# A change to a kernel

A Trainium2 kernel in raw Bass. Each change is traced through the code before it is run; then its result is given, and at the end why.

## The inputs

The reference program's inputs, by name, type and shape:

~~~text
x: float32 [64, 128, 256]
ctx_1024: float32 [64, 128, 256]
mask_BxS2_ik0: int32 [64, 128]
g_xattn: float32 [1]
g_ffn: float32 [1]
L0_xattn_Wq: float32 [256, 256]
L0_xattn_bq: float32 [256]
L0_xattn_Wk: float32 [256, 256]
L0_xattn_bk: float32 [256]
L0_xattn_Wv: float32 [256, 256]
L0_xattn_bv: float32 [256]
L0_ffn_Wg: float32 [8, 256]
L0_ffn_W1: float32 [8, 512, 256]
L0_ffn_W2: float32 [8, 256, 512]
L0_ffn_W3: float32 [8, 512, 256]
~~~

## The kernel

This version passes the check below. Parts that the changes do not touch are left out, as marked.

~~~python
from contextlib import ExitStack
import numpy as np
import concourse.bass as bass
from concourse import mybir
F32 = mybir.dt.float32
BF16 = mybir.dt.bfloat16
FP16 = mybir.dt.float16
F32R = mybir.dt.float32r
I32 = mybir.dt.int32
U32 = mybir.dt.uint32
ALU = mybir.AluOpType
ACT = mybir.ActivationFunctionType
AX_X = mybir.AxisListType.X
P = 128
D = 256
# ... lines 16 to 19 left out
KD = D // P
VW = 32
# ... lines 22 to 24 left out
E = 8
F = 512
ROW = D + E
# ... lines 28 to 30 left out
A_K, B_K = RG - 1, RG
# ... lines 32 to 35 left out
DVE_CUTS, ACT_CUTS = 3, 3
CUTS = DVE_CUTS + ACT_CUTS
# ... lines 38 to 44 left out
R_AT, ST_AT = P, 2 * P
# ... lines 46 to 53 left out
    def times(self, n, more=0):
        return self.k * (8 * n) + (self.s * n + more)
    def turn(self, ring, n, more=0):
# ... lines 57 to 74 left out
    def times(self, n, more=0):
        return self.k * (2 * n) + (self.p * n + more)
    def turn(self, n, more=0):
# ... lines 78 to 84 left out
def wait(eng, sem, value):
    if value > 0:
        eng.wait_ge(sem, value)
class Chain:
    def __init__(self, eng, sem, base=0):
        self.eng, self.sem, self.base, self.n = eng, sem, base, 0
# ... lines 91 to 94 left out
def attention(nc, ctx, w, x, ctx_t, mask, g_x, wq, bq, wk, bk, wv, bv, wg_t, out, rows, scores_t,
# ... lines 96 to 99 left out
    def sb(name, shape, dt=F32):
        return ctx.enter_context(nc.sbuf_tensor(name, shape, dt))
    def sem(name):
        return ctx.enter_context(nc.semaphore(name))
    def bank(name, dt=F32):
        return ctx.enter_context(nc.psum_tensor(name, [P, 512], dt))
    ident = w["ident"]
    w_raw = [sb(f"w_raw_{i}", [P, KD, D]) for i in "kqv"]
    w_hi = [sb(f"w_hi_{i}", [P, KD, D], F32R) for i in "kqv"]
    w_lo = [sb(f"w_lo_{i}", [P, KD, D], F32R) for i in "kqv"]
# ... lines 110 to 141 left out
    row = [w["xg"][1][:, GB * p:GB * (p + 1), :] for p in range(2)]
# ... lines 143 to 149 left out
    ends, own_ends, same, same_act = w["ends"], sb("own_ends", [P, 2]), w["same"], w["same_act"]
# ... lines 151 to 210 left out
    with nc.Block() as block:
        @block.sync
        def _(sp):
# ... lines 214 to 264 left out
            def store_x2(g):
                if g.ok:
                    sp.wait_ge(x2_done, g.times(4, 4))
                    sp.dma_start(out[bass.ds(g.tok, GT), :].rearrange("(t p) d -> p t d", p=P), x2[g.p][:]).then_inc(s_out[g.p], 16)
            def store_rows(g):
                if g.ok:
                    sp.wait_ge(st_out, g.times(1, 1))
                    sp.dma_start(rows[bass.ds(g.tok, GT), :].rearrange("(t p) d -> p t d", p=P), row[g.p]).then_inc(s_row[g.p], 16)
# ... lines 273 to 319 left out
        def _(pool):
            for p in range(2):
                pool.memset(k_st[p][:], 0.0).then_inc(s_ones, 1)
            pool.memset(ident[:], 0.0).then_inc(w["s_id"], 1)
            pool.wait_ge(w["s_id"], 1)
            pool.affine_select(out=ident[:], in_=ident[:], compare_op=ALU.not_equal, fill=1.0, base=0,
# ... lines 326 to 350 left out
            def context_lo(g):
                if g.ok:
                    wait(pool, f_done, g.times(8, -8))
                    for k in range(KD):
                        pool.wait_ge(ch_done, g.times(KD, k + 1))
                        pool.tensor_tensor(c_lo[g.p][:, k, :], c_t[:, k, :], c_hi[g.p][:, k, :].bitcast(F32), ALU.subtract).then_inc(cl_done, 1)
# ... lines 357 to 365 left out
            def search_consts():
                c = Chain(pool, s_turn)
                c.link(pool.memset(in_turn[:], 1.0))
                c.link(pool.affine_select(out=in_turn[:], in_=in_turn[:], compare_op=ALU.is_ge, fill=0.0, base=0,
                                          pattern=[[-E, GB]], channel_multiplier=1))
                c.link(pool.affine_select(out=in_turn[:], in_=in_turn[:], compare_op=ALU.is_ge, fill=0.0, base=E - 1,
                                          pattern=[[E, GB]], channel_multiplier=-1))
# ... lines 373 to 397 left out
        def _(act):
            def f_wait(g, u):
                act.wait_ge(f_done, g.times(8, f_place(g, u) + 1))
            def xn_t_out(g, k):
                if g.ok:
                    f_wait(g, k)
                    act.activation(xn_hi[:, k, :], f_bank(g, k)[:], ACT.Copy).then_inc(xh_done, 1)
            def weights_hi(i, ready):
                act.wait_ge(ready, 32)
                act.activation(w_hi[i][:], w_raw[i][:], ACT.Copy).then_inc(wh_done, 1)
            def context_hi(g):
                if g.ok:
                    act.wait_ge(s_c, g.times(16, 16))
                    wait(act, f_done, g.times(8, -8))
                    for k in range(KD):
                        act.activation(c_hi[g.p][:, k, :], c_t[:, k, :], ACT.Copy).then_inc(ch_done, 1)
# ... lines 414 to 433 left out
            def exp(b, q, ps=b_ps):
                if b.ok:
# ... lines 436 to 439 left out
                    act.activation(p_t[b.s % 2][:, 4 * r:4 * r + 4, :], ps[q % 2][:].rearrange("p (h s) -> p h s", s=P),
                                   ACT.Exp, scale=SCALE).then_inc(exp_done, 1)
            def negate(b):
                if b.ok:
                    act.wait_ge(mt_done, b.times(1, 1))
                    wait(act, s_m[b.s % 2], b.turn(2, 16))
                    act.activation(neg_m[b.s % 2][:], m_ps[0:HEADS, 0:P], ACT.Copy, scale=-1.0).then_inc(neg_done, 1)
            def pv_copy(b, ps=pv_ps):
                if b.ok:
                    act.wait_ge(pv_done, b.times(1, 1))
                    wait(act, ot_done, b.times(1, -1))
                    act.activation(o_t[b.s % 2][:], ps[:].rearrange("p (a s) -> p a s", s=P), ACT.Copy).then_inc(pv_out, 1)
# ... lines 452 to 458 left out
            def xt2_copy(g, k, ps=pv_ps):
                if g.ok:
                    act.wait_ge(xt2_done, g.times(2, k + 1))
                    wait(act, r_done, g.times(1))
                    act.activation(xn2_t[:, k, :], ps[:], ACT.Copy).then_inc(xt2_out, 1)
            def router_out(g):
                if g.ok:
                    act.wait_ge(r_done, g.times(1, 1))
                    act.activation(scores_of(g), m_ps[:, R_AT:R_AT + P], ACT.Copy).then_inc(r_out, 1)
# ... lines 468 to 523 left out
            def last_turned():
                act.wait_ge(xt_last, 1)
                act.wait_ge(r_done, NG - 1)
                act.activation(xn2_t[:, 0, :], pv_ps[:], ACT.Copy).then_inc(xo_act, 1)
# ... lines 528 to 549 left out
        def _(dve):
# ... lines 551 to 563 left out
            def weights_rest(i):
                dve.wait_ge(wh_done, i + 1)
                dve.tensor_tensor(w_lo[i][:], w_raw[i][:], w_hi[i][:].bitcast(F32), ALU.subtract).then_inc(wl_done, 1)
            def xn_rest(g, k):
                if g.ok:
                    dve.wait_ge(xh_done, g.times(2, k + 1))
                    dve.tensor_tensor(xn_lo[:, k, :], f_bank(g, k)[:], xn_hi[:, k, :].bitcast(F32), ALU.subtract).then_inc(f_free[k], 1)
# ... lines 571 to 600 left out
            def row_scores(g):
                if g.ok:
                    dve.wait_ge(st_done, g.times(1, 1))
                    dve.tensor_copy(row[g.p][:, :, D:ROW],
                                    m_ps[:, ST_AT:ST_AT + P].rearrange("p (t e) -> p t e", e=VW)[:, :, 0:E]).then_inc(st_out, 1)
            def score_ends(g):
                if g.ok:
                    dve.wait_ge(r_out, g.times(1, 1))
                    at = g.times(1)
                    for i, op in enumerate((ALU.max, ALU.min)):
                        dve.tensor_reduce(rm[:, i, at:at + 1], scores_of(g), AX_X, op, negate=(i == 1)).then_inc(rm_done, 1)
            def again():
                dve.wait_ge(w["s_id"], 2)
                dve.tensor_copy(expert_of[:].rearrange("p (n e) -> p n e", e=E),
                                ident[0:E, 0:E].unsqueeze(1).to_broadcast([E, CHUNKS, E])).then_inc(s_again, 1)
                dve.tensor_copy(row_of[:].rearrange("p (n e) -> p n e", e=VW),
                                ident[0:VW, 0:VW].unsqueeze(1).to_broadcast([VW, GB, VW])).then_inc(s_again, 1)
            def of_turns():
# ... lines 619 to 622 left out
                dve.tensor_scalar(off_expert[:], m_ps[:, R_AT:R_AT + P], 1.0, BIG, ALU.subtract, ALU.mult).then_inc(s_same, 1)
# ... lines 624 to 653 left out
            def divide(b, ps=o_ps):
# ... lines 655 to 657 left out
                o = ps[:].rearrange("p (h v) -> p h v", v=VW)
                wait(dve, ot_out, b.times(1))
                dve.reciprocal(rden[:], o[:, :, DH]).then_inc(rd_done, 1)
            def scale_out(b, ps=o_ps, to=o_n):
# ... lines 662 to 666 left out
                if to is o_n:
                    wait(dve, x2_done, b.times(1))
                o = ps[:].rearrange("p (h v) -> p h v", v=VW)
# ... lines 670 to 800 left out
        def _(pe):
            def front(g, u):
# ... lines 803 to 805 left out
                ps = f_bank(g, u)
# ... lines 807 to 813 left out
                if u < 2:
                    pe.wait_ge(s_xn, g.times(4, 4))
                    for t in range(GB):
                        mm = pe.transpose(ps[:, t * P:(t + 1) * P], xn[:, t, u * P:(u + 1) * P], ident[:])
                elif u < 6:
                    w_, hi, lo = (0, c_hi[g.p], c_lo[g.p]) if u < 4 else (1, xn_hi, xn_lo)
                    if first(g):
                        pe.wait_ge(wl_done, w_ + 1)
# ... lines 822 to 827 left out
                    cols = slice(i * P, (i + 1) * P)
                    passes_ = [(a, x_, k) for a, x_ in ((w_hi, hi), (w_lo, hi), (w_hi, lo)) for k in range(KD)]
                    for n, (a, x_, k) in enumerate(passes_):
                        mm = pe.matmul(ps[:], a[w_][:, k, cols], x_[:, k, :], start=(n == 0), stop=(n == len(passes_) - 1))
                else:
                    if first(g):
                        pe.wait_ge(wl_done, 3)
                    for t in range(2):
                        tok = slice((2 * (u - 6) + t) * P, (2 * (u - 6) + t + 1) * P)
                        passes_ = [(x_[g.p], a, k) for x_, a in ((c_hi, w_hi), (c_hi, w_lo), (c_lo, w_hi)) for k in range(KD)]
                        for n, (x_, a, k) in enumerate(passes_):
                            mm = pe.matmul(ps[:, t * D:(t + 1) * D], x_[:, k, tok], a[2][:, k, :], start=(n == 0), stop=(n == len(passes_) - 1))
                mm.then_inc(f_done, 1)
            def scores(b, x):
# ... lines 842 to 852 left out
                for t in range(TILES):
                    for i in range(2):
                        if b.ok:
                            r, tok = RG * (2 * x + i), slice(b.j * P, (b.j + 1) * P)
                            p = b.group.p
                            mm = pe.matmul(a_ps[i][:, t * P:(t + 1) * P], q_st[p][r:r + A_K, t, tok], k_st[p][r:r + A_K, t, tok],
                                           start=True, stop=True)
                            if t == TILES - 1:
                                mm.then_inc(a_done, 1)
                    for i in range(2):
                        if back.ok:
                            r, tok = RG * (2 * (1 - x) + i), slice(back.j * P, (back.j + 1) * P)
                            p = back.group.p
                            mm = pe.matmul(b_ps[i][:, t * P:(t + 1) * P], k_st[p][r:r + B_K, t, tok], q_st[p][r:r + B_K, t, tok],
                                           start=True, stop=True)
                            if t == TILES - 1:
                                mm.then_inc(b_done, 1)
            def values(b, q, back, ps=pv_ps):
                if not b.ok:
                    return
                if q == 0:
# ... lines 874 to 877 left out
                    if ps is pv_ps:
# ... lines 879 to 882 left out
                for i in range(4):
                    h = 4 * q + i
                    mm = pe.matmul(ps[VW * i:VW * (i + 1), q * P:(q + 1) * P], v_aug[b.group.p][:, b.j, h, :],
                                   p_t[b.s % 2][:, h, :], start=True, stop=True)
                if q == 3:
                    mm.then_inc(pv_done, 1)
# ... lines 889 to 892 left out
            def router(g, b):
                if g.ok:
# ... lines 895 to 897 left out
                    for k in range(KD):
                        for t in range(GB):
                            mm = pe.matmul(m_ps[VW * t:VW * (t + 1), R_AT:R_AT + P], wg_sb[:, k, :, :].rearrange("p u e -> p (u e)"), xn2_t[:, k, t * P:(t + 1) * P],
                                           start=(k == 0), stop=(k == KD - 1))
                    mm.then_inc(r_done, 1)
            def scores_back(g, b):
                if g.ok:
                    pe.wait_ge(r_out, g.times(1, 1))
                    m_free(b)
                    pe.transpose(m_ps[:, ST_AT:ST_AT + P], scores_of(g), ident[:]).then_inc(st_done, 1)
# ... lines 908 to 914 left out
            def spread_ends():
                pe.wait_ge(s_ends, 1)
                for i in range(2):
                    mm = pe.matmul(a_ps[0][:, i * P:(i + 1) * P], ends[:, i:i + 1].to_broadcast([P, P]), ident[:], start=True, stop=True)
                mm.then_inc(s_bcast, 1)
            def max_t(b):
                use, g = b.back(1), b.group.on(-3)
                if use.ok:
# ... lines 923 to 930 left out
                    pe.transpose(m_ps[0:HEADS, 0:P], m_sb[use.s % 2][:], ident[:]).then_inc(mt_done, 1)
            def out_back(use, ps=o_ps):
                if use.ok:
# ... lines 934 to 936 left out
                    for a in range(4):
                        mm = pe.transpose(ps[:, a * P:(a + 1) * P], o_t[use.s % 2][:, a, :], ident[:])
                    mm.then_inc(ot_done, 1)
            def xn2_back(g, k, b, ps=pv_ps):
                if g.ok:
                    if b is not None:
# ... lines 943 to 946 left out
                    for t in range(GB):
                        mm = pe.transpose(ps[:, t * P:(t + 1) * P], row[g.p][:, t, k * P:(k + 1) * P], ident[:])
                    mm.then_inc(xt2_done, 1)
            def last_scores(b, x):
# ... lines 951 to 954 left out
                ps, p, tok = (b_ps, a_ps)[x], b.group.p, slice(b.j * P, (b.j + 1) * P)
                for t in range(TILES):
                    for i in range(2):
                        r = RG * (2 * (1 - x) + i)
                        mm = pe.matmul(ps[i][:, t * P:(t + 1) * P], k_st[p][r:r + B_K, t, tok], q_st[p][r:r + B_K, t, tok],
                                       start=True, stop=True)
                        if t == TILES - 1:
                            mm.then_inc(b_done, 1)
            def last_back():
                pe.wait_ge(pv_out, NB - 1)
                pe.wait_ge(ot_out, NB - 1)
                for t in range(GB):
                    pe.wait_ge((n_act, n_dve)[t % 2], t // 2 + 1)
                    for k, ps in enumerate((pv_ps, o_ps)):
                        mm = pe.transpose(ps[:, t * P:(t + 1) * P], row[1][:, t, k * P:(k + 1) * P], ident[:])
                        if t == GB - 1:
                            mm.then_inc(xt_last, 1)
            def last_router():
                pe.wait_ge(r_out, NG - 1)
                for k in range(KD):
                    pe.wait_ge((xo_act, xo_dve)[k], 1)
                    for t in range(GB):
                        mm = pe.matmul(m_ps[VW * t:VW * (t + 1), R_AT:R_AT + P], wg_sb[:, k, :, :].rearrange("p u e -> p (u e)"), xn2_t[:, k, t * P:(t + 1) * P],
                                       start=(k == 0), stop=(k == KD - 1))
                mm.then_inc(r_done, 1)
# ... lines 980 to 1035 left out
            spread_ends()
            xn2_back(group(NG - 2), 0, None, b_ps[1])
            xn2_back(group(NG - 2), 1, None, a_ps[1])
            router(group(NG - 2), edge)
            last_back()
            last_router()
# ... lines 1042 to 1050 stand in the diff
    ST = CAP // P
    T = n_tok // P
    TP = 2 * T
    EP = E // 2
    NG = n_tok // GT
# ... lines 1056 to 1061 stand in the diff
    def sb(name, shape, dt=F32):
        return ctx.enter_context(nc.sbuf_tensor(name, shape, dt))
    def sem(name):
        return ctx.enter_context(nc.semaphore(name))
    sc, rm, xg, ident = w["sc"], w["rm"], w["xg"], w["ident"]
    scores_all = xg[0][:].rearrange("p a b -> p (a b)")[:, 0:NG * P]
    late = range(NG - 2, NG)
    ts = sb("ts", [TP, EP, P])
    same, same_act, ends, steps, nth, low, cuts = (w["same"], w["same_act"], w["ends"], w["steps"], w["nth"], w["low"], w["cuts"])
    neg_top, top_all = sb("neg_top", [P, E]), sb("top_all", [P, E])
# ... lines 1072 to 1086 left out
    before, tile_diff, from_last = sb("before", [TP, TP], FP16), sb("tile_diff", [TP, TP], FP16), sb("from_last", [TP, TP], FP16)
# ... lines 1088 to 1091 left out
    pos = sb("pos", [P, E * ST])
    idx = [sb(f"idx{p}", [P, ST], U32) for p in range(2)]
# ... lines 1094 to 1099 left out
    x_hi = [sb(f"x_hi{p}", [P, KD, CAP], F32R) for p in range(2)]
    x_lo = [sb(f"x_lo{p}", [P, KD, CAP], F32R) for p in range(2)]
    w_hi = [[sb(f"w{i}_hi{p}", [P, KD, F], F32R) for i in (1, 3)] + [sb(f"w2_hi{p}", [P, FT, D], F32R)] for p in range(2)]
    w_lo = [[sb(f"w{i}_lo{p}", [P, KD, F], F32R) for i in (1, 3)] + [sb(f"w2_lo{p}", [P, FT, D], F32R)] for p in range(2)]
    raw_s, e_s, sum_s, inv = sb("raw_s", [P, ST]), sb("e_s", [P, ST]), sb("sum_s", [P, 1]), sb("inv", [P, 1])
    weight = [sb(f"weight{p}", [P, ST]) for p in range(2)]
    act_h = [sb(f"act_h{i}", [P, SPAN]) for i in range(4)]
    hid_hi = [sb(f"hid_hi{i}", [P, FT, SPAN], F32R) for i in range(HT)]
    hid_lo = [sb(f"hid_lo{i}", [P, FT, SPAN], F32R) for i in range(HT)]
    y = [sb(f"y_{i}", [P, D]) for i in range(ST)]
    banks = [ctx.enter_context(nc.psum_tensor(f"bank{i}", [P, 512], F32)) for i in range(8)]
# ... lines 1111 to 1125 stand in the diff
    s_low, s_base, s_top = w["s_low"], sem("s_base"), w["s_top"]
    s_out, s_pair, s_th_ps, s_th = sem("s_bracket"), sem("s_pair"), sem("s_th_ps"), sem("s_th")
    s_above, s_tied, s_place, s_left = sem("s_above"), sem("s_tied"), sem("s_place"), sem("s_left")
    s_taken, s_chosen, s_count, s_start, s_begun = sem("s_taken"), sem("s_chosen"), sem("s_count"), sem("s_start"), sem("s_begun")
    s_pick, s_pos, s_idx, s_idx_add = sem("s_pick"), sem("s_pos"), sem("s_idx"), sem("s_idx_add")
    s_g, s_gf, s_one = sem("s_g3"), sem("s_gf"), sem("s_one3")
    s_w = [sem(f"s_w{p}") for p in range(2)]
    s_xg = [[sem(f"s_xg{p}_{h}") for h in range(HT)] for p in range(2)]
    w_hi_done, w_lo_done, x_hi_done = sem("w_hi_done"), sem("w_lo_done"), sem("x_hi_done")
    t_done, t_out = sem("t_done"), sem("t_out")
    s_raw, s_es, z_done, s_inv, s_wt = sem("s_raw"), sem("s_es"), sem("z_done"), sem("s_inv"), sem("s_wt")
    h1_done, h3_done, silu_done, gate_done = sem("h1_done"), sem("h3_done"), sem("silu_done"), sem("gate_done")
# ... lines 1138 to 1140 left out
    def sync(sp):
        def load(e):
            if e < E:
                wait(sp, w_lo_done, 3 * (e - 1))
                for dst, src in zip(raw_w[e % 2], (w1_t, w3_t, w2_t)):
                    sp.dma_start(dst[:], src.rearrange("e (k p) n -> p e k n", p=P)[:, e]).then_inc(s_w[e % 2], 16)
        for t in range(GB):
            sp.dma_start(scores_t[E * t:E * (t + 1), :], scores_all[VW * t:VW * t + E, :]).then_inc(w["s_scr"], 16)
        load(0)
        sp.dma_start(gf_raw[:], g_f.rearrange("(a n) -> a n", a=1).to_broadcast([P, 1])).then_inc(s_g, 16)
        for i, g in enumerate(late):
            sp.wait_ge(s_late, i + 1)
            sp.dma_start(rows[g * GT:(g + 1) * GT, :].rearrange("(t p) d -> p t d", p=P),
                         xg[1][:, GB * (g % 2):GB * (g % 2 + 1), :]).then_inc(w["s_row"][g % 2], 16)
# ... lines 1155 to 1161 left out
        for e in range(E):
            load(e + 2)
        for p in range(2):
            sp.wait_ge(s_w[p], 48 * E // 2)
    def gpsimd(pool):
# ... lines 1167 to 1194 left out
        c.link(pool.tensor_tensor(tile_diff[:], tile_diff[:], from_last[:], ALU.subtract))
# ... lines 1196 to 1203 left out
        def gather(e, halves):
            if e >= E:
                return
            if e < 2:
                for p in range(2):
                    pool.wait_ge(w["s_row"][p], 16 * (NG // 2))
# ... lines 1210 to 1219 stand in the diff
            pool.wait_ge(s_idx_add, e + 1)
            for st in range(ST):
                pool.wait_ge(y_out, ST * e + st + 1)
                pool.indirect_dma_start(out[:, :], bass.IndirectOffsetOnAxis(ap=idx_add[e % 2][:, st:st + 1], axis=0),
                                        y[st][:], None, compute_op=ALU.add).then_inc(s_add[st], 16)
        gather(0, range(HT))
        gather(1, range(HT))
        for e in range(E):
            add(e)
            gather(e + 2, range(HT))
        for st in range(ST):
            pool.wait_ge(s_add[st], 16 * E)
    def scalar(act):
        def count_(r):
# ... lines 1234 to 1236 left out
            for n in range(ACT_CUTS):
                at = CUTS * r + DVE_CUTS + n
                with nc.allow_low_precision("whole numbers up to 512"):
                    act.activation(junk_a[:, n, :], sc[:], ACT.Sign, bias=cuts[:, at:at + 1], scale=-1.0,
                                   accum_out=cnt_a[:, n:n + 1]).then_inc(s_cnt_a, 1)
        def weights_hi(e, i):
            if e < E:
                act.wait_ge(s_w[e % 2], 48 * (e // 2) + 48)
                if i < 2:
                    wait(act, h3_done, HID * (e - 1))
                else:
                    wait(act, y_done, ST * (e - 1))
                act.activation(w_hi[e % 2][i][:], raw_w[e % 2][i][:], ACT.Copy).then_inc(w_hi_done, 1)
        def tokens_hi(e, i):
            if e < E:
# ... lines 1252 to 1258 stand in the diff
                wait(act, s_wt, e)
                act.activation(e_s[:], raw_s[:], ACT.Exp, bias=neg_top[:, e:e + 1], accum_out=sum_s[:]).then_inc(s_es, 1)
        def silu(e, n):
            act.wait_ge(h1_done, HID * e + n + 1)
            wait(act, hid_lo_done, HID * e + n - 3)
            act.activation(act_h[n % 4][:], h1_ps[n % 2][:, 0:SPAN], ACT.Silu).then_inc(silu_done, 1)
        def product_hi(e, n):
            act.wait_ge(gate_done, HID * e + n + 1)
            if n % FT == 0:
                wait(act, y_done, ST * (e - 1) + (n // FT + 1) * TT)
            act.activation(hid_hi[n // FT][:, n % FT, :], act_h[n % 4][:], ACT.Copy).then_inc(hid_hi_done, 1)
        def y_copy(e, st):
            act.wait_ge(y_done, ST * e + st + 1)
            act.wait_ge(s_wt, e + 1)
            wait(act, s_add[st], 16 * e)
            act.activation(y[st][:], y_ps[st % 2][:, 0:D], ACT.Copy, scale=weight[e % 2][:, st:st + 1]).then_inc(y_out, 1)
# ... lines 1275 to 1283 left out
        for e in range(E):
            for n in range(HID):
                if (e, n) == (0, 2):
                    tokens_hi(0, 2)
                    tokens_hi(0, 3)
                    weigh(0)
                silu(e, n)
                if n > 0:
# ... lines 1292 to 1299 stand in the diff
                if st == 4:
                    weigh(e + 1)
    def vector(dve):
        def count_(r):
            dve.wait_ge(s_cut, r + 1)
            for n in range(DVE_CUTS):
                at = CUTS * r + n
                dve.tensor_scalar(junk_d[:, n, :], sc[:], cuts[:, at:at + 1], -float(GT // 2), ALU.is_ge, ALU.add,
                                  accum_out=cnt_d[:, n:n + 1]).then_inc(s_cnt_d, 1)
        def top(r):
# ... lines 1310 to 1313 left out
            if r == 1:
                dve.wait_ge(s_bcast, 1)
                dve.tensor_reduce(top_all[:], bound_ps[:, 0:P].rearrange("p (t e) -> p e t", e=E), AX_X, ALU.max).then_inc(s_top, 1)
# ... lines 1317 to 1319 left out
            if r in (1, 2):
                g = late[r - 1]
                dve.wait_ge(s_late_ps, r)
                dve.tensor_copy(xg[1][:, GB * (g % 2):GB * (g % 2 + 1), D:ROW],
                                banks[2 + r][:, 0:P].rearrange("p (t e) -> p t e", e=VW)[:, :, 0:E]).then_inc(s_late, 1)
# ... lines 1325 to 1349 left out
        dve.tensor_scalar(passed_[:], ge[:], 1.0, BIG, ALU.subtract, ALU.mult).then_inc(s_out, 1)
# ... lines 1351 to 1363 left out
        def rank_tied(a):
            dve.tensor_scalar(above[:, a, :], ts[:, a, :], th[:, a, 1:2], 0.0, ALU.is_gt, ALU.add,
                              accum_out=n_above[:, a:a + 1]).then_inc(s_above, 1)
            dve.wait_ge(s_above, a + 1)
            dve.scalar_tensor_tensor(out=tied[:, a, :], in0=ts[:, a, :], scalar=th[:, a, 0:1], in1=above[:, a, :],
                                     op0=ALU.is_ge, op1=ALU.subtract).then_inc(s_tied, 1)
            dve.wait_ge(s_tied, a + 1)
            dve.tensor_tensor_scan(place[:, a, :], ones_h[:], tied[:, a, :], 0.0, ALU.mult, ALU.add).then_inc(s_place, 1)
        def choose(a):
            dve.wait_ge(s_left, a + 1)
            dve.scalar_tensor_tensor(out=chosen[:, a, :], in0=place[:, a, :], scalar=mat_ps[a][0:TP, LEFT_AT:LEFT_AT + 1],
                                     in1=tied[:, a, :], op0=ALU.is_le, op1=ALU.mult).then_inc(s_taken, 1)
            dve.wait_ge(s_taken, a + 1)
            dve.tensor_tensor(chosen[:, a, :], chosen[:, a, :], above[:, a, :], ALU.add).then_inc(s_chosen, 1)
            dve.wait_ge(s_chosen, a + 1)
            dve.tensor_tensor_scan(count[:, a, :], ones_h[:], chosen[:, a, :], 0.0, ALU.mult, ALU.add).then_inc(s_count, 1)
        def place_slots(a):
            dve.wait_ge(s_start, a + 1)
            dve.tensor_scalar(begun[:, a, :], slot[:], mat_ps[a][0:TP, START_AT:START_AT + 1], None,
                              ALU.is_ge).then_inc(s_begun, 1)
            dve.tensor_copy(diff[:, a, 0:P], mat_ps[a][0:TP, DIFF_AT:DIFF_AT + P]).then_inc(s_begun, 1)
        def positions(e, sts):
# ... lines 1386 to 1392 stand in the diff
                                      ALU.is_le, ALU.add, accum_out=pos[:, n:n + 1]).then_inc(s_pos, 1)
# ... lines 1394 to 1403 stand in the diff
            dve.tensor_copy(idx_add[e % 2][:], pos[:, ST * e:ST * (e + 1)]).then_inc(s_idx_add, 1)
        def weights_lo(e, i):
            if e < E:
                dve.wait_ge(w_hi_done, 3 * e + i + 1)
                if i < 2:
                    wait(dve, h3_done, HID * (e - 1))
                else:
                    wait(dve, y_done, ST * (e - 1))
                dve.tensor_tensor(w_lo[e % 2][i][:], raw_w[e % 2][i][:], w_hi[e % 2][i][:].bitcast(F32), ALU.subtract).then_inc(w_lo_done, 1)
        def tokens_lo(e, i):
            if e < E:
                k, h = i % KD, i // KD
# ... lines 1416 to 1427 stand in the diff
            dve.wait_ge(z_done, e + 1)
            dve.reciprocal(inv[:], z_ps).then_inc(s_inv, 1)
            dve.wait_ge(s_inv, e + 1)
            dve.wait_ge(s_gf, 1)
            wait(dve, y_out, ST * (e - 1))
            dve.tensor_scalar(weight[e % 2][:], e_s[:], inv[:, 0:1], gf[:, 0:1], ALU.mult, ALU.mult).then_inc(s_wt, 1)
        def gate(e, n):
            dve.wait_ge(h3_done, HID * e + n + 1)
            dve.wait_ge(silu_done, HID * e + n + 1)
            dve.tensor_tensor(act_h[n % 4][:], act_h[n % 4][:], h3_ps[n % 2][:, 0:SPAN], ALU.mult).then_inc(gate_done, 1)
        def product_lo(e, n):
            dve.wait_ge(hid_hi_done, HID * e + n + 1)
            if n % FT == 0:
                wait(dve, y_done, ST * (e - 1) + (n // FT + 1) * TT)
            dve.tensor_tensor(hid_lo[n // FT][:, n % FT, :], act_h[n % 4][:], hid_hi[n // FT][:, n % FT, :].bitcast(F32),
                              ALU.subtract).then_inc(hid_lo_done, 1)
# ... lines 1444 to 1462 stand in the diff
            for n in range(HID):
                if (e, n) == (0, 2):
                    tokens_lo(0, 2)
                    tokens_lo(0, 3)
                    raw(0)
                gate(e, n)
                if a is not None and n == 5:
# ... lines 1470 to 1479 stand in the diff
                if n == 3:
                    list_to_add(e)
                if a is not None and n == 1:
                    rank_tied(a)
                if n - lag in SPLIT_AT:
                    weights_lo(e + 1, SPLIT_AT[n - lag])
            product_lo(e, HID - 1)
            raw(e + 1)
            if a is not None:
                place_slots(a)
            positions(e + 2, range(0, 3))
            tokens_lo(e + 1, 0)
            positions(e + 2, range(3, 6))
            tokens_lo(e + 1, 1)
            positions(e + 2, range(6, ST))
            for h in range(HT):
                list_of(e + 2, h)
            tokens_lo(e + 1, 2)
            tokens_lo(e + 1, 3)
    def tensor(pe):
        for i, g in enumerate(late):
            pe.transpose(banks[3 + i][:, 0:P], scores_all[:, g * P:(g + 1) * P], ident[:]).then_inc(s_late_ps, 1)
        for r in range(ROUNDS):
            if r == 1:
                pe.wait_ge(w["s_ends"], 2)
                pe.matmul(bound_ps[:, 0:P], ends[:, 0:1].to_broadcast([P, P]), ident[:], start=True, stop=True).then_inc(s_bcast, 1)
# ... lines 1506 to 1508 left out
            pe.matmul(tot_ps[:, DVE_CUTS:CUTS], same_act[:], cnt_a[:], start=True, stop=True).then_inc(s_tot, 1)
        pe.wait_ge(s_find, FIND_CONSTS)
        pe.wait_ge(s_pair, 1)
        pe.matmul(th_ps[0:TP, 0:2 * EP], parity[:].rearrange("p b t -> p (b t)"), by_pair[:].rearrange("p a i -> p (a i)"),
                  start=True, stop=True).then_inc(s_th_ps, 1)
# ... lines 1514 to 1521 stand in the diff
            pe.matmul(at, less_before[:], place[:, a, P - 1:P], start=False, stop=True).then_inc(s_left, 1)
        def starts(a):
            pe.wait_ge(s_count, a + 1)
            pe.matmul(mat_ps[a][0:TP, START_AT:START_AT + 1], before[:], count[:, a, P - 1:P], start=True, stop=True)
            at = mat_ps[a][0:TP, DIFF_AT:DIFF_AT + P]
            pe.matmul(at, tile_diff[:], count[:, a, :], start=True, stop=False)
            pe.matmul(at, from_last[:], count[:, a, P - 1:P].to_broadcast([TP, P]), start=False, stop=True).then_inc(s_start, 1)
        def picks(e, sts):
            if e < E:
                a, rows_ = e // 2, slice((e % 2) * T, (e % 2 + 1) * T)
                for st in sts:
# ... lines 1533 to 1546 stand in the diff
                for t in range(TT):
                    mm = pe.transpose(t_ps[i % 2][:, t * P:(t + 1) * P], xg[e % 2][:, h * TT + t, k * P:(k + 1) * P], ident[:])
                mm.then_inc(t_done, 1)
        def total(e):
            pe.wait_ge(s_es, e + 1)
            wait(pe, y_out, ST * e)
            pe.matmul(z_ps, ones[:], sum_s[:], start=True, stop=True).then_inc(z_done, 1)
        def products(ps, e, i, f, h):
            passes_ = [(w_, x_, k) for k in range(KD) for w_, x_ in ((w_hi, x_hi), (w_hi, x_lo), (w_lo, x_hi))]
            for n, (w_, x_, k) in enumerate(passes_):
# ... lines 1557 to 1583 stand in the diff
            h, t = st // TT, slice((st % TT) * P, (st % TT + 1) * P)
            pe.wait_ge(hid_lo_done, HID * e + (h + 1) * FT)
            pe.wait_ge(w_lo_done, 3 * e + 3)
            if e == 0 and st == 0:
                pe.wait_ge(s_pos, 2 * ST)
            if st == 1:
                pe.wait_ge(s_inv, e + 1)
            wait(pe, y_out, ST * e + st - 1)
            passes_ = [(h_, w_, f) for f in range(FT) for h_, w_ in ((hid_hi, w_hi), (hid_hi, w_lo), (hid_lo, w_hi))]
            for n, (h_, w_, f) in enumerate(passes_):
                mm = pe.matmul(y_ps[st % 2][:, 0:D], h_[h][:, f, t], w_[e % 2][2][:, f, :], start=(n == 0), stop=(n == len(passes_) - 1))
            mm.then_inc(y_done, 1)
        def busy(ps, n):
            for _ in range(n):
                pe.matmul(ps[:, 0:512], same[:], slot[:, 0:512], start=True, stop=True)
# ... lines 1599 to 1625 stand in the diff
                    total(e)
                if a is not None and n == 3:
# ... lines 1628 to 1635 stand in the diff
                    pe.wait_ge(silu_done, HID * e + HID - 1)
                    picks(e + 2, range(0, 3))
                if st == 1:
                    pe.wait_ge(silu_done, HID * e + HID)
                    picks(e + 2, range(3, 6))
                if st == 2:
                    pe.wait_ge(gate_done, HID * e + HID)
                    picks(e + 2, range(6, ST))
# ... lines 1644 to 1659 left out
def build(nc, x, ctx_t, mask, g_x, g_f, wq, bq, wk, bk, wv, bv, wg_t, w1_t, w3_t, w2_t, out):
    n_tok = x.shape[0]
    rows = nc.dram_tensor("rows_scratch", (n_tok, ROW), F32, kind="Internal").ap()
    scores_t = nc.dram_tensor("scores_scratch", (GB * E, n_tok // GB), F32, kind="Internal").ap()
    mask_bias = nc.dram_tensor("mask_scratch", (1, n_tok), F32, kind="Internal").ap()
    with ExitStack() as whole:
        w = {"ident": whole.enter_context(nc.sbuf_tensor("ident", [P, P], F32)),
             "sc": whole.enter_context(nc.sbuf_tensor("sc", [P, n_tok // CHUNKS], F32)),
             "rm": whole.enter_context(nc.sbuf_tensor("rm", [P, 2, n_tok // GT], F32)),
             "nth": whole.enter_context(nc.sbuf_tensor("nth", [P, CUTS], F32)),
             "powers": whole.enter_context(nc.sbuf_tensor("powers", [P, ROUNDS], F32)),
             "steps": whole.enter_context(nc.sbuf_tensor("steps", [P, ROUNDS], F32)),
             "cuts": whole.enter_context(nc.sbuf_tensor("cuts", [P, SLOTS], F32)),
             "low": [whole.enter_context(nc.sbuf_tensor(f"low{i}", [P, 1], F32)) for i in range(2)],
             "ends": whole.enter_context(nc.sbuf_tensor("ends", [P, 2], F32)),
             "same": whole.enter_context(nc.sbuf_tensor("same", [P, P], FP16)),
             "same_act": whole.enter_context(nc.sbuf_tensor("same_act", [P, P], FP16)),
             "xg": [whole.enter_context(nc.sbuf_tensor(f"xg{p}", [P, n_tok // E // P, ROW], F32)) for p in range(2)],
             "s_id": whole.enter_context(nc.semaphore("s_id")),
             "s_ends": whole.enter_context(nc.semaphore("s_ends")),
             "s_cut": whole.enter_context(nc.semaphore("s_cut")),
             "s_low": whole.enter_context(nc.semaphore("s_low")),
             "s_top": whole.enter_context(nc.semaphore("s_top")),
             "s_sign": whole.enter_context(nc.semaphore("s_sign")),
             "s_scr": whole.enter_context(nc.semaphore("s_scr")),
             "s_row": [whole.enter_context(nc.semaphore(f"s_row{p}")) for p in range(2)],
             "rm_done": whole.enter_context(nc.semaphore("rm_done")),
# ... lines 1687 to 1730 left out
~~~

## The check

Each version is built for the chip and then run in the instruction-level simulator with its race detector on. The run must end, and the outputs must be finite and agree with the reference within bounds. A version can fail by a data race, a semaphore race, a deadlock, NaN or inf, wrong values, a read of memory that it has not written, or a refusal by the build. The simulator fills memory that was never written with NaN and refuses most reads of bytes that still belong to an earlier tile.

## Change 1, to the kernel above

~~~diff
--- before.py
+++ after.py
@@ -1042,9 +1042,10 @@
 TRANS_AT = {0: 0, 2: 1, 3: 2, 5: 3}
 SPLIT_AT = {1: 0, 3: 1, 5: 2}
 PICK_RING = 4
+EARLY_AT = {6: 0, 7: 1}
 FIND_CONSTS = 29
 LEFT_AT, START_AT, DIFF_AT, Z_AT = 0, 1, P, 511
-PAIR_OF = {1: 2, 3: 3}
+PAIR_OF = {0: 1, 1: 2, 3: 3}
 def choose_and_run(nc, ctx, w, rows, scores_t, g_f, w1_t, w3_t, w2_t, out):
     n_tok = out.shape[0]
     CAP = n_tok // E
@@ -1056,6 +1057,7 @@
     HT = CAP // 512
     SPAN = CAP // HT
     TT = SPAN // P
+    HALF = SPAN // 2
     FT = F // P
     TRANS = KD * HT
     HID = HT * FT
@@ -1111,15 +1113,22 @@
     tot_ps, bound_ps, th_ps = banks[0], banks[1], banks[2]
     t_ps, h1_ps, y_ps, h3_ps = banks[1:3], banks[3:5], banks[5:7], [banks[7], banks[0]]
     z_ps = y_ps[1][:, Z_AT:Z_AT + 1]
-    mat_ps = [banks[7], banks[0], t_ps[1], t_ps[1]]
+    mat_ps = [banks[7], t_ps[1], t_ps[1], t_ps[1]]
     later_ps = [h1_ps[0], h1_ps[1], h3_ps[1]]
     def pick_ps(n):
-        if n < ST + TT:
+        if n < ST:
             return banks[3 + n % PICK_RING][:, 0:P + 1]
-        i = n % ST if n >= 2 * ST else n - ST - TT
-        b = later_ps[i // 3] if n >= 2 * ST else y_ps[i // 3]
+        i = n % ST
+        b = y_ps[i // 3 % 2] if n < 2 * ST else later_ps[i // 3]
         return b[:, (i % 3) * (P + 1):(i % 3 + 1) * (P + 1)]
+    def gathered(eng, e, h):
+        if e // 2 + h == 0 and e % 2 == 0:
+            for q in range(2):
+                eng.wait_ge(s_first[q], 16 * TT // 2)
+        else:
+            eng.wait_ge(s_xg[e % 2][h], 16 * TT * (e // 2 + (0 if e % 2 + h == 0 else 1)))
     s_ts = sem("s_ts")
+    s_first = [sem(f"s_first{q}") for q in range(2)]
     s_late_ps, s_late, s_most = sem("s_late_ps"), sem("s_late"), sem("s_most")
     s_find, s_bcast = sem("s_find"), sem("s_bcast2")
     s_cut, s_cnt_d, s_cnt_a, s_tot, s_ge = w["s_cut"], sem("s_cnt_d"), sem("s_cnt_a"), sem("s_tot"), sem("s_ge")
@@ -1210,10 +1219,11 @@
             wait(pool, t_done, TRANS * (e - 1))
             wait(pool, s_raw, e - 1)
             for h in halves:
-                pool.wait_ge(s_idx, HT * e + h + 1)
                 for st in range(h * TT, (h + 1) * TT):
+                    pool.wait_ge(s_idx, 1 if e + st // 2 == 0 else HT * e + h + 2)
+                    ready = s_first[st // 2] if e + h == 0 else s_xg[e % 2][h]
                     pool.indirect_dma_start(xg[e % 2][:, st, :], None, rows[:, :],
-                                            bass.IndirectOffsetOnAxis(ap=idx[e % 2][:, st:st + 1], axis=0)).then_inc(s_xg[e % 2][h], 16)
+                                            bass.IndirectOffsetOnAxis(ap=idx[e % 2][:, st:st + 1], axis=0)).then_inc(ready, 16)
         def add(e):
             for st in range(ST):
                 wait(pool, s_add[st], 16 * e)
@@ -1252,7 +1262,11 @@
                 k, h = i % KD, i // KD
                 act.wait_ge(t_done, TRANS * e + i + 1)
                 wait(act, h3_done, HID * (e - 1))
-                act.activation(x_hi[e % 2][:, k, h * SPAN:(h + 1) * SPAN], t_ps[i % 2][:, 0:SPAN], ACT.Copy).then_inc(x_hi_done, 1)
+                if e + h == 0:
+                    act.activation(x_hi[0][:, :, i * HALF:(i + 1) * HALF], t_ps[i][:].rearrange("p (k n) -> p k n", k=KD),
+                                   ACT.Copy).then_inc(x_hi_done, 1)
+                else:
+                    act.activation(x_hi[e % 2][:, k, h * SPAN:(h + 1) * SPAN], t_ps[i % 2][:, 0:SPAN], ACT.Copy).then_inc(x_hi_done, 1)
         def weigh(e):
             if e < E:
                 act.wait_ge(s_raw, e + 1)
@@ -1292,8 +1306,10 @@
                     product_hi(e, n - 1)
                 if n in SPLIT_AT:
                     weights_hi(e + 1, SPLIT_AT[n])
+                if e == E - 1 and n in EARLY_AT:
+                    y_copy(e, EARLY_AT[n])
             product_hi(e, HID - 1)
-            for st in range(ST):
+            for st in range(len(EARLY_AT) if e == E - 1 else 0, ST):
                 y_copy(e, st)
                 if st in TRANS_AT:
                     tokens_hi(e + 1, TRANS_AT[st])
@@ -1386,7 +1402,7 @@
             if e < E:
                 for st in sts:
                     n = ST * e + st
-                    dve.wait_ge(s_pick, n + 1 if n < ST + TT else ST * e + sts[-1] + 1)
+                    dve.wait_ge(s_pick, n + 1 if n < ST else ST * e + sts[-1] + 1)
                     wait(dve, s_pos, n - 1)
                     g = pick_ps(n)
                     dve.tensor_scalar(cnt_junk[n % 2][:], g[:, 0:P], slot_of[:, st:st + 1], g[:, P:P + 1],
@@ -1394,10 +1410,15 @@
         def list_of(e, h):
             if e < E:
                 for i in range(HT):
-                    wait(dve, s_xg[e % 2][i], 16 * TT * (e // 2))
+                    if e > 1:
+                        gathered(dve, e - 2, i)
                 dve.wait_ge(s_pos, ST * e + (h + 1) * TT)
                 cols = slice(h * TT, (h + 1) * TT)
                 dve.tensor_copy(idx[e % 2][:, cols], pos[:, ST * e + h * TT:ST * e + (h + 1) * TT]).then_inc(s_idx, 1)
+        def first_list(q):
+            cols = slice(q * TT // 2, (q + 1) * TT // 2)
+            dve.wait_ge(s_pos, (q + 1) * TT // 2)
+            dve.tensor_copy(idx[0][:, cols], pos[:, cols]).then_inc(s_idx, 1)
         def list_to_add(e):
             for st in range(ST):
                 wait(dve, s_add[st], 16 * (e - 1))
@@ -1416,12 +1437,17 @@
                 dve.wait_ge(x_hi_done, TRANS * e + i + 1)
                 wait(dve, h3_done, HID * (e - 1))
                 cols = slice(h * SPAN, (h + 1) * SPAN)
-                dve.tensor_tensor(x_lo[e % 2][:, k, cols], t_ps[i % 2][:, 0:SPAN], x_hi[e % 2][:, k, cols].bitcast(F32),
-                                  ALU.subtract).then_inc(t_out, 1)
+                if e + h == 0:
+                    cols = slice(i * HALF, (i + 1) * HALF)
+                    dve.tensor_tensor(x_lo[0][:, :, cols], t_ps[i][:].rearrange("p (k n) -> p k n", k=KD),
+                                      x_hi[0][:, :, cols].bitcast(F32), ALU.subtract).then_inc(t_out, 1)
+                else:
+                    dve.tensor_tensor(x_lo[e % 2][:, k, cols], t_ps[i % 2][:, 0:SPAN], x_hi[e % 2][:, k, cols].bitcast(F32),
+                                      ALU.subtract).then_inc(t_out, 1)
         def raw(e):
             if e < E:
                 for h in range(HT):
-                    dve.wait_ge(s_xg[e % 2][h], 16 * TT * (e // 2 + 1))
+                    gathered(dve, e, h)
                 wait(dve, s_es, e)
                 dve.tensor_copy(raw_s[:].unsqueeze(2), xg[e % 2][:, :, D + e:D + e + 1]).then_inc(s_raw, 1)
         def weights(e):
@@ -1444,19 +1470,18 @@
         rank_tied(0)
         choose(0)
         place_slots(0)
-        for h in range(HT):
-            positions(0, range(h * TT, (h + 1) * TT))
-            list_of(0, h)
+        for q in range(2):
+            positions(0, range(q * TT // 2, (q + 1) * TT // 2))
+            first_list(q)
+        positions(0, range(TT, ST))
+        list_of(0, 1)
         weights_lo(0, 0)
         weights_lo(0, 1)
-        rank_tied(1)
-        choose(1)
-        place_slots(1)
-        positions(1, range(0, TT))
+        tokens_lo(0, 0)
+        positions(1, range(0, 3))
+        tokens_lo(0, 1)
+        positions(1, range(3, 6))
         list_of(1, 0)
-        tokens_lo(0, 0)
-        tokens_lo(0, 1)
-        weights_lo(0, 2)
         for e in range(E):
             lag = 2 if e == 0 else 1
             a = PAIR_OF.get(e)
@@ -1470,10 +1495,10 @@
                     choose(a)
                 if n > 0:
                     product_lo(e, n - 1)
+                if (e, n) == (0, 0):
+                    weights_lo(0, 2)
                 if e == 0 and n == 1:
-                    positions(1, range(TT, TT + 3))
-                if e == 0 and n == 2:
-                    positions(1, range(TT + 3, ST))
+                    positions(1, range(6, ST))
                     list_of(1, 1)
                 if n == (3 if e == 0 else 1):
                     weights(e)
@@ -1514,8 +1539,8 @@
         def left(a):
             pe.wait_ge(s_place, a + 1)
             pe.wait_ge(s_above, a + 1)
-            if a > 1:
-                pe.wait_ge(t_out, TRANS * (2 * a - 2))
+            if a > 0:
+                pe.wait_ge(t_out, TRANS * max(2 * a - 2, 1))
             at = mat_ps[a][0:TP, LEFT_AT:LEFT_AT + 1]
             pe.matmul(at, ones_h[:], eighth[:], start=True, stop=False)
             pe.matmul(at, less_half[:], n_above[:, a:a + 1], start=False, stop=False)
@@ -1533,14 +1558,24 @@
                     n = ST * e + st
                     if st == 0:
                         pe.wait_ge(s_begun, 2 * (a + 1))
-                    if n < ST + TT:
+                    if n < ST:
                         wait(pe, s_pos, n - (PICK_RING - 1))
+                    if e == 1 and st > 5:
+                        pe.wait_ge(s_pos, ST + 3)
                     pe.matmul(pick_ps(n), begun[rows_, a, st * P:(st + 1) * P], diff[rows_, a, :],
                               start=True, stop=True).then_inc(s_pick, 1)
         def transposes(e, i):
             if e < E:
                 k, h = i % KD, i // KD
-                pe.wait_ge(s_xg[e % 2][h], 16 * TT * (e // 2 + 1))
+                if e + h == 0:
+                    pe.wait_ge(s_first[i], 16 * TT // 2)
+                    for c in range(KD):
+                        for t in range(TT // 2):
+                            at = c * HALF + t * P
+                            mm = pe.transpose(t_ps[i][:, at:at + P], xg[0][:, i * (TT // 2) + t, c * P:(c + 1) * P], ident[:])
+                    mm.then_inc(t_done, 1)
+                    return
+                gathered(pe, e, h)
                 wait(pe, t_out, TRANS * e + i - 1)
                 if i == 1 and e - 1 in PAIR_OF:
                     pe.wait_ge(s_begun, 2 * (PAIR_OF[e - 1] + 1))
@@ -1557,27 +1592,34 @@
                 mm = pe.matmul(ps[:, 0:SPAN], w_[e % 2][i][:, k, f], x_[e % 2][:, k, h * SPAN:(h + 1) * SPAN],
                                start=(n == 0), stop=(n == len(passes_) - 1))
             return mm
-        def first_products(f):
-            for k in range(KD):
-                pe.wait_ge(x_hi_done, k + 1)
-                for i, (w_, x_) in enumerate(((w_hi, x_hi), (w_lo, x_hi), (w_hi, x_lo))):
-                    if i == 2:
-                        pe.wait_ge(t_out, k + 1)
-                    mm = pe.matmul(h1_ps[0][:, 0:SPAN], w_[0][0][:, k, f], x_[0][:, k, 0:SPAN],
-                                   start=(k + i == 0), stop=(k == KD - 1 and i == 2))
+        def first_products(ps, i, n, q):
+            f, cols = slice(n * P, (n + 1) * P), slice(q * HALF, (q + 1) * HALF)
+            passes_ = [(w_, x_, k) for w_, x_ in ((w_hi, x_hi), (w_lo, x_hi), (w_hi, x_lo)) for k in range(KD)]
+            for m, (w_, x_, k) in enumerate(passes_):
+                if x_ is x_lo:
+                    pe.wait_ge(t_out, q + 1)
+                mm = pe.matmul(ps[n][:, cols], w_[0][i][:, k, f], x_[0][:, k, cols], start=(m == 0), stop=(m == len(passes_) - 1))
             return mm
+        def first_hidden():
+            pe.wait_ge(w_lo_done, 2)
+            pe.wait_ge(s_pos, ST)
+            for q in range(2):
+                transposes(0, q)
+                pe.wait_ge(x_hi_done, q + 1)
+                for n in range(2):
+                    for i, ps, done in ((0, h1_ps, h1_done), (1, h3_ps, h3_done)):
+                        mm = first_products(ps, i, n, q)
+                        if q == 1:
+                            mm.then_inc(done, 1)
         def hidden(e, n):
             h, f = n // FT, slice((n % FT) * P, (n % FT + 1) * P)
             if n == 0:
                 pe.wait_ge(w_lo_done, 3 * e + 2)
-                pe.wait_ge(s_pos, ST + TT if e == 0 else min(ST * (e + 2), ST * E))
-            if e + n == 0:
-                first_products(f).then_inc(h1_done, 1)
+                pe.wait_ge(s_pos, min(ST * (e + 2), ST * E))
             if n % FT == 0:
                 pe.wait_ge(t_out, TRANS * e + KD * (h + 1))
             wait(pe, silu_done, HID * e + n - 1)
-            if e + n > 0:
-                products(h1_ps[n % 2], e, 0, f, h).then_inc(h1_done, 1)
+            products(h1_ps[n % 2], e, 0, f, h).then_inc(h1_done, 1)
             wait(pe, gate_done, HID * e + n - 1)
             products(h3_ps[n % 2], e, 1, f, h).then_inc(h3_done, 1)
         def down(e, st):
@@ -1599,27 +1641,21 @@
         left(0)
         starts(0)
         picks(0, range(ST))
+        busy(t_ps[1], 4)
+        pe.wait_ge(s_pos, ST)
+        picks(1, range(0, 6))
         busy(t_ps[1], 6)
-        left(1)
-        busy(t_ps[1], 2)
-        starts(1)
-        picks(1, range(0, TT))
-        pe.wait_ge(s_begun, 4)
-        transposes(0, 0)
-        transposes(0, 1)
-        pe.wait_ge(s_pos, ST + TT)
-        busy(y_ps[1], 2)
+        first_hidden()
         for e in range(E):
             a = PAIR_OF.get(e)
             for n in range(HID):
                 if (e, n) == (0, 2):
                     transposes(0, 2)
                     transposes(0, 3)
-                hidden(e, n)
-                if e == 0 and n == 0:
-                    picks(1, range(TT, TT + 3))
+                if e > 0 or n > 1:
+                    hidden(e, n)
                 if e == 0 and n == 1:
-                    picks(1, range(TT + 3, ST))
+                    picks(1, range(6, ST))
                 if n == (3 if e == 0 else 1):
                     if e == 0:
                         pe.wait_ge(s_pos, 2 * ST)
@@ -1628,8 +1664,11 @@
                     left(a)
                 if a is not None and n == HID - 1:
                     starts(a)
+                if e == E - 1 and n + 1 in EARLY_AT:
+                    down(e, EARLY_AT[n + 1])
             for st in range(ST):
-                down(e, st)
+                if e < E - 1 or st >= len(EARLY_AT):
+                    down(e, st)
                 if st in TRANS_AT:
                     transposes(e + 1, TRANS_AT[st])
                 if st == 0:
~~~

### Trace

1. Hunks in diff order.
   - Constants: `EARLY_AT` is added and `PAIR_OF` gains `0: 1`.
   - `HALF` is added.
   - `mat_ps[1]` moves from `banks[0]` to `t_ps[1]`. `pick_ps` puts picks 8..15 in `y_ps`. `gathered` and `s_first` are new.
   - Pool `gather` changes its `s_idx` waits and the semaphore it raises.
   - ACT `tokens_hi` gets a first-half form, and early `y_copy` calls are added for the last expert.
   - DVE: `positions`, `list_of`, `first_list`, `tokens_lo` and `raw` change; the prologue and the e=0 loop are reordered.
   - PE: `left`, `picks`, `transposes`, `first_products`, `first_hidden` and `hidden` change; the prologue is rebuilt and two `down` calls move earlier.

2. Sizes. `TRANS_AT` serves indices 0..3, so TRANS = KD*HT = 4 and HT = 2. From `HT = CAP // 512`, with SPAN 512, CAP = 1024. Then ST = 8, TT = 4, HALF = 256, FT = 4, HID = 8. Banks: `t_ps` is 1 and 2, `h1_ps` 3 and 4, `y_ps` 5 and 6, `h3_ps` 7 and 0.

3. Do the list counts match? `first_list(0)`, `first_list(1)`, `list_of(0,1)`, `list_of(1,0)` and `list_of(1,1)` raise `s_idx` to 1, 2, 3, 4, 5. The pool waits 1 for e=0 st 0–1, 2 for st 2–3, 3 for h=1, 4 and 5 for e=1, and 6 for e=2 h=0. Each is the value of its own list. `first_list(1)` writes columns 2:4 while gathers read 0:2, so there is no overlap.

4. Gather completions. For e=0 h=0, two DMAs raise each `s_first[q]` by 16, and waits ask 32, the full sum. A partial sum, against which the Trainium skill warns for DMAs sharing a semaphore, is never used. `s_xg[0][0]` now starts with e=2, and `gathered(2,0)` asks 64*(1+0) = 64. `gathered(0,1)` and `gathered(1,h)` ask 64; `gathered(3,0)` asks 128. All agree. `list_of(2,h)` waits for `gathered(dve, 0, i)` before rewriting `idx[0]`; e below 2 has no earlier reader there.

5. Picks. n 0..7 ring over banks 3..6 as before. PE then does `pe.wait_ge(s_pos, ST)`, so DVE has read them all. `picks(1, range(0, 6))` puts st 0–2 in bank 5 and 3–5 in bank 6. DVE waits `s_pick` 11 before reading bank 5, when PE has left it, and 14 before bank 6. Could st 6 and 7, back in bank 5 at columns 0..257, overwrite unread picks? `if e == 1 and st > 5: pe.wait_ge(s_pos, ST + 3)` asks 11, meaning st 0–2 are consumed. DVE reads st 6 and 7 only at `s_pick` 16.

6. Later users of banks 5 and 6: `total(0)` follows `pe.wait_ge(s_pos, 2 * ST)`, and `down(0,0)` has the same wait. Three picks end at column 387, below `Z_AT` 511.

7. First tokens. `transposes(0,i)` writes `at = c * HALF + t * P`, i.e. 0, 128, 256, 384, from token blocks 2i and 2i+1. ACT reads the bank as `(k n)`, [P,2,256], into `x_hi[0][:, :, i*256:(i+1)*256]`. Shapes and token order agree. DVE has one PSUM input and one SBUF input, which the Trainium skill permits. Banks 1 and 2 each receive one batch; PE follows its own `busy` in bank 2. `transposes(0,2)` waits `t_out` 1 and `transposes(0,3)` waits 2, so reuse is covered.

8. `first_hidden`. Its banks are 3, 4, 7, 0. Banks 3 and 4 are free at `s_pos` 8. Bank 7, `mat_ps[0]`, was read by `place_slots(0)`, and `picks` waits `s_begun` 2. Bank 0 no longer holds `mat_ps[1]`; its remaining earlier use is `tot_ps`, in the search before `left(0)`.
   Does the second half's `start=True` destroy the first half? By the Trainium skill it clears written-bits over the bank, not data. The q=0 group in columns 0:256 is finished, nothing accumulates there again, so its sums stay. Readers wait `h1_done` or `h3_done`, raised only at q=1 after both halves of that bank.

9. Products read `x_hi` after `x_hi_done` q+1 and `x_lo` after `t_out` q+1, where each count covers both k. `w_lo_done` 2 covers w1 and w3. `hidden(0,2)` and `hidden(0,3)` need columns 0:512, already ordered by `t_out` 2. At n=4 the wait is 0 + 2*2 = 4. `silu_done` 1 and `gate_done` 1 free banks 3 and 7 for n=2.

10. Does the prologue cycle? PE issues picks 8..13 before `first_hidden`. DVE does `weights_lo(0,0)`, `weights_lo(0,1)`, `tokens_lo(0,0)`, positions 0–2, `tokens_lo(0,1)`, positions 3–5, `list_of(1,0)`. PE's q=0 products need `t_out` 1, which DVE gives without needing those products. Then `transposes(0,1)` releases ACT and DVE. `gate(0,0)` comes next and `weights_lo(0,2)` after it; `w_lo_done` 3 is first needed on PE at `down(0,0)`. ACT's prologue lines are left out and unchanged; `tokens_hi(0,0)` and `(0,1)` must stand there, because only 2 and 3 are in the loop.

11. Pair 1 moved into e=0. DVE runs `rank_tied(1)` at n=1. PE's visible n=3 branch performs `left(1)`, which asks `t_out` >= 4*max(0,1) = 4. Tokens 2 and 3 are done by DVE at the start of n=2, so bank 2 is free and the wait can be met. `choose(1)` runs at n=5, `starts(1)` at n=7, `place_slots(1)` after `raw(1)`. Between left and starts nothing printed writes bank 2.

12. Tight point: `picks(2)` at e=0 st=0 needs `s_begun` 4. DVE reaches `place_slots(1)` after `product_lo(0,7)` and `raw(1)`. `raw(1)` needs gather 1, issued by Pool before `add(0)` from lists ready at n=1, and `s_es` 1. None depends on PE's later work. `transposes(1,0)` uses bank 1; `transposes(1,1)` has `e - 1 in PAIR_OF` true and waits `s_begun` 4 before touching bank 2. No cycle and no overwrite. `hidden(1,0)` then waits `s_pos` 24.

13. Last expert. PE issues `down(7,0)` after n=5 and `down(7,1)` after n=6. `hid_lo_done` 60 comes from `product_lo(7,3)` in DVE's n=4 trip. `y_out` 55 and 56 free banks 5 and 6; `s_inv` 8 closes the `z_ps` read, since `weights(7)` runs at n=1. ACT's n=6 `y_copy(7,0)` waits `y_done` 57 and `s_add[0]` 112, which Pool's `add(6)` supplies from e=6 copies. `silu(7,6)` follows `hidden(7,6)`, which PE issues after `down(7,0)` without needing that copy. `down(7,2)` waits `y_out` 57, given by it. The remaining `down` and `y_copy` calls start at st 2, so each tile is made and copied once, in order.

14. Earlier `xg[0]` writes: the first gathers still follow the search and `place_slots(0)`, after the scores have passed to scratch and `ts`. `gather(2)` waits `t_done` 4 and `s_raw` 1; the new transposes still give one increment per index. Two semaphores and no tensors are added.

15. No fault is found. The riskiest access is the reuse of bank 2 for pair 1 inside e=0, closed by `pe.wait_ge(t_out, TRANS * max(2 * a - 2, 1))` before it and the `s_begun` wait in `transposes` after it. The forecast is a pass, the remaining doubt lying in the omitted prologue lines.

Verdict before the run: it passes the check (chance of passing: 86 in 100).

### Result

The version passed the check.

## Why change 1 passed

A near version failed with a data race:

~~~text
PsumBankConflict: PSUM bank conflict (core 0): PE WRITE(bank5) and the earlier PE WRITE(bank5) both use PSUM bank 5, partitions 0-31, and nothing orders them: the earlier instruction is PE instruction #4619 and engine PE is only synchronized with PE instructions through #4616. PSUM collision: two Tensor Engine matmuls from different row tiles (stationary operands at SBUF partitions 0 and 64, tiling mode 64x128) write the same PSUM bank quadrant (partitions 0-127 and 0-127) without ordering. The PE array runs different row tiles of one tiling mode concurrently; on trn2 this is NRT error 1004 (PSUM_COLLISION) at 4 or more fp32 columns per matmul and silently wrong sums at 1-2 columns.
[cut]
~~~

From that version to this one:

~~~diff
--- before.py
+++ after.py
@@ -1642,6 +1642,8 @@
         starts(0)
         picks(0, range(ST))
+        busy(t_ps[1], 4)
+        pe.wait_ge(s_pos, ST)
         picks(1, range(0, 6))
-        busy(t_ps[1], 10)
+        busy(t_ps[1], 6)
         first_hidden()
         for e in range(E):
~~~

The riskiest place is the hand-over from `picks(0, range(ST))` to `picks(1, range(0, 6))`. In `picks`, `rows_` is `slice((e % 2) * T, (e % 2 + 1) * T)`. CAP is 1024, so T is 64: expert 0 reads stationary partitions 0–63 and expert 1 reads 64–127, two row tiles. Picks 0–7 ring over banks 3, 4, 5, 6, so picks 2 and 6 write bank 5; the first expert-1 pick also writes bank 5 through `y_ps`.

`pe.wait_ge(s_pos, ST)` keeps this right. Its eighth increment needs DVE to have read all eight picks, so every earlier write has finished.

The near version lacks that wait and the `busy(t_ps[1], 4)` before it. There the last ring wait, at n = 7, asks for `s_pos` 4, which proves only picks 0–3. The message agrees: PE is synchronized only through #4616, and the unordered bank 5 write is #4619, likely pick 6 against pick 8. Its tiles start at partitions 0 and 64.

The rule is in the message and the Trainium skill's PSUM page: different row tiles may not write one bank quadrant at the same time, and software must order them. Before this change, picks 8–11 kept the ring's wait of `n - (PICK_RING - 1)`, 5 at n = 8.

On a chip. No chip run of this version is shown, and a pass in the simulator leaves that open.

The trace in hindsight. The forecast was right. Step 5 decided it: it quoted `pe.wait_ge(s_pos, ST)` and saw that all eight picks are read before banks 5 and 6 are reused. It gave only the DVE reads as the reason and missed that `rows_` puts the two experts' matmuls in different row tiles, so PE program order would not suffice. Step 15 ranked the bank 2 reuse as riskiest and did not name this hand-over.

Step 10 rested on left-out ACT prologue lines, and step 14 on unseen lines for the earlier `xg[0]` use; the pass settles both doubts for the simulator only.

To carry over. When matmuls of one tiling mode that take their stationary operand from different partition halves are moved next to each other and reuse a PSUM bank quadrant, check for a wait or an explicit drain proving that the earlier half's writes completed; PE program order does not order different row tiles of one tiling mode.
